# A change to a kernel

A Trainium2 kernel in Tile for eight cores. Each change is traced through the code before it is run; then its result is given, and at the end why.

## The inputs

From the reference program:

~~~python
kernel_name = 'mk_xattn_seq_d2_seqx_r2_433d2f'
~~~

The reference program's inputs, by name, type and shape, before any split over the cores:

~~~text
x: bfloat16 [4, 1024, 512]
ctx_1024: bfloat16 [4, 1024, 512]
L0_xattn_Wq1: bfloat16 [16, 512, 32]
L0_xattn_Wk1: bfloat16 [16, 512, 32]
L0_xattn_Wv1: bfloat16 [16, 512, 32]
L0_xattn_Wq2: bfloat16 [16, 512, 32]
L0_xattn_Wk2: bfloat16 [16, 512, 32]
L0_xattn_Wv2: bfloat16 [16, 512, 32]
L0_xattn_ln1_g: bfloat16 [512]
L0_xattn_ln1_b: bfloat16 [512]
L0_xattn_ln2_g: bfloat16 [512]
L0_xattn_ln2_b: bfloat16 [512]
L0_xattn_ln3_g: bfloat16 [512]
L0_xattn_ln3_b: bfloat16 [512]
L0_xattn_fc1_w: bfloat16 [512, 512]
L0_xattn_fc1_b: bfloat16 [512]
L0_xattn_fc2_w: bfloat16 [512, 512]
L0_xattn_fc2_b: bfloat16 [512]
~~~

## The kernel

This version passes the check below. Parts that the changes do not touch are left out, as marked.

~~~python
import numpy as np
import ml_dtypes
import concourse.bass as bass
import concourse.tile as tile
from concourse import mybir
from concourse.masks import make_identity
from concourse.libnrt import PhysicalAddress, get_dma_mask_from_physical, logical_to_physical_core_id
from concourse.kernels.custom_comms.operand import DstId, remote_transfer
BF = mybir.dt.bfloat16
F32 = mybir.dt.float32
ALU = mybir.AluOpType
ACTF = mybir.ActivationFunctionType
AX = mybir.AxisListType
H, D, DK, S, B = 16, 512, 32, 1024, 4
EPS = 1e-5
NPT = 16
PVLAG = 7
GROUPS = [list(range(8))]
# ... lines 19 to 23 left out
def _consts():
# ... lines 25 to 30 left out
    tkey = np.zeros((3, S), np.float32)
# ... lines 32 to 40 left out
    for cp in range(2):
        for m in range(4):
            tidx2[:, cp * 4 + m] = 256 * m + 2 * p + cp
    tkey[2] = tidx2.T.reshape(-1)
    return diag.astype(ml_dtypes.bfloat16), tidx, tidx2, tkey, tq
def kernel(tc, ins, outs):
    nc = tc.nc
    x, ctx = ins["x"], ins["ctx_1024"]
    W = {k: ins["L0_xattn_" + k] for k in (
        "Wq1", "Wk1", "Wv1", "Wq2", "Wk2", "Wv2", "ln1_g", "ln1_b", "ln2_g", "ln2_b",
# ... lines 51 to 62 left out
    from contextlib import ExitStack
    PE, ACT, DVE, POOL = (mybir.EngineType.PE, mybir.EngineType.Activation,
                          mybir.EngineType.DVE, mybir.EngineType.Pool)
    with ExitStack() as es:
        cp = es.enter_context(tc.tile_pool(name="const", bufs=1))
        big = es.enter_context(tc.tile_pool(name="big", bufs=1))
        stg = es.enter_context(tc.tile_pool(name="stg", bufs=3))
        ptp = es.enter_context(tc.tile_pool(name="pt", bufs=NPT))
        wk = es.enter_context(tc.tile_pool(name="wk", bufs=2))
        sm = es.enter_context(tc.tile_pool(name="sm", bufs=3))
        psp = es.enter_context(tc.tile_pool(name="ps", bufs=1, space=bass.MemoryType.PSUM))
        es.enter_context(tc.manual_schedule(engines={PE, ACT, DVE, POOL}))
        def bank(b, shape, dtype=F32):
            two = int(np.prod(shape[1:])) * (2 if dtype == BF else 4) > 2048
            return psp.tile(shape, dtype, name="bk%d%s" % (b, "w" if two else ""), offset=2048 * b)
        def pair_exchange(moves):
            dsts = [d for d, _ in moves]
            with tc.collective(replica_groups=GROUPS, shared_outs=dsts, sems=2) as cc:
                passed = cc.remote_sem_update_broadcast(cc.sems[1]).ins
                n = 0
                for arm in tc.SwitchCoreId([POOL], n=128):
# ... lines 84 to 87 left out
                    for d, s in moves:
                        cc.remote_dma_fused([remote_transfer(
                            dst_ids=[DstId(rid=pa.rid, pnc=pa.pnc)], dma_engine_mask=mask,
                            remote_sem=cc.sems[0].sem, src=s, dst=d)])
                cc.wait_inc(cc.sems[0], n, acquire=dsts)
                cc.wait_inc(cc.sems[1], passed.remote_sem_inc(), acquire=dsts)
        x_sb = big.tile([128, 8, D], BF, name="x_sb", tag="A")
# ... lines 95 to 98 left out
        def load_half(name, eng, pool, dst=None, which=None):
            t = pool.tile([128, 8, 4, DK], BF, name="wst" if pool is stg else "w_" + name) if dst is None else dst
            wv = W[name].rearrange("(c h) (p j) k -> c p h (j k)", c=2, p=128)
            eng.dma_start(out=t[:].rearrange("p h j k -> p h (j k)") if dst is None else t,
                          in_=wv[bass.ds(par if which is None else which, 1)].squeeze(0))
            return t
        def relayout(dst, src, eng=None):
            (eng or nc.vector).tensor_copy(dst.rearrange("p j (h k) -> p h j k", k=DK), src)
        wk1n = load_half("Wk1", nc.sync, stg)
        wq1n = load_half("Wq1", nc.scalar, stg)
        wv1 = load_half("Wv1", nc.sync, big)
        x0T = cp.tile([128, 4], BF, name="x0T")
        nc.scalar.dma_start(out=x0T[:], in_=x[0, 0].rearrange("(p j) -> p j", p=128))
        diag = cp.tile([128, 2, 128], BF, name="diag")
        nc.scalar.dma_start(out=diag[:], in_=diag_d[bass.ds(par, 1)].squeeze(0).rearrange("p q a i -> p q (a i)"))
        tidx = cp.tile([128, 8], F32, name="tidx")
        nc.scalar.dma_start(out=tidx[:], in_=tidx_d[bass.ds(par, 1)].squeeze(0))
        ctx_sb = big.tile([128, 2, 4, D], BF, name="ctx_sb")
        cv = ctx[0].rearrange("(m p two) d -> two p m d", p=128, two=2)
        for c in range(2):
            nc.sync.dma_start(out=ctx_sb[:, c], in_=cv[c])
        xo = big.tile([128, 4, D], BF, name="xo")
        xov = x[0].rearrange("(m p two) d -> two p m d", p=128, two=2)
        wk2n = load_half("Wk2", nc.sync, stg)
        wv2 = load_half("Wv2", nc.sync, big)
# ... lines 124 to 128 left out
        for nme in ("fc1_w", "fc2_w"):
            t = stg.tile([128, 4, D], BF, name="wst")
            nc.sync.dma_start(out=t[:], in_=W[nme].rearrange("(c p) i -> p c i", p=128))
            fcn.append(t)
        tidx2 = cp.tile([128, 8], F32, name="tidx2")
        nc.sync.dma_start(out=tidx2[:], in_=tidx2_d[:, :])
        cols = cp.tile([128, 5, 4], BF, name="cols")
        for i, (nme, pat) in enumerate((("fc1_b", "(c p) -> p c"), ("ln2_g", "(c p) -> p c"), ("ln2_b", "(c p) -> p c"),
                                        ("ln3_g", "(p c) -> p c"), ("ln3_b", "(p c) -> p c"))):
            nc.sync.dma_start(out=cols[:, i, :], in_=W[nme].rearrange(pat, p=128))
        bc = {}
        for nme in ("ln1_g", "ln1_b", "ln2_g", "ln2_b", "fc2_b", "ln3_g", "ln3_b"):
            t = cp.tile([128, D], BF, name="bc_" + nme)
            nc.sync.dma_start(out=t[:], in_=W[nme][:].partition_broadcast(128))
            bc[nme] = t
        ident = cp.tile([128, 128], BF, name="ident")
        make_identity(nc, ident[:])
        ones = cp.tile([128, 128], BF, name="ones")
        nc.vector.memset(ones[:], 1.0)
        mhalf = cp.tile([128, 1], F32, name="mhalf")
        nc.vector.memset(mhalf[:], -0.5)
        colf = cp.tile([128, 5, 4], F32, name="colf")
        def vcopy(o, i):
            nc.vector.tensor_copy(o, i)
        def acopy(o, i):
            nc.scalar.copy(o, i)
        K1T = big.tile([128, 2, S], BF, name="K1T")
        Q1T = big.tile([128, 2, 2, 512], BF, name="Q1T")
        V1 = big.tile([128, 8, 8, 33], BF, name="V1")
        xT = big.tile([128, 4, S], BF, name="xT", tag="E")
        wk1 = big.tile([128, 4, 256], BF, name="wk1")
        wq1 = big.tile([128, 4, 256], BF, name="wq1")
        wk2 = big.tile([128, 4, 256], BF, name="wk2")
        wq2 = big.tile([128, 4, 512], BF, name="wq2")
        ctxT = big.tile([128, 4, S], BF, name="ctxT")
        V2 = [big.tile([128, 8, 8, 33], BF, name="V2_%d" % i) for i in range(2)]
        lens = cp.tile([128, 2, H], F32, name="lens")
        dnx = [0]
        def dn(shape, dtype=F32):
            dnx[0] ^= 1
            return bank(6 + dnx[0], shape, dtype)
        def qcols(k, qs):
            return xT[:, k, :].rearrange("p (j two i) -> p j two i", two=2, i=64)[:, :, qs, :]
        def projT(dst, w, chunk, rhs_of_k, cpy, b=None):
            ps = dn([128, 512]) if b is None else bank(b, [128, 512])
# ... lines 174 to 176 left out
            cpy(dst, ps[:])
        def k1_half(chunk, half, cpy=vcopy, b=None):
            projT(K1T[:, chunk, half * 512:(half + 1) * 512], wk1, chunk,
                  lambda k: xT[:, k, half * 512:(half + 1) * 512], cpy, b)
        def q1_part(chunk, qs, part, cpy=vcopy, b=None):
            ps = dn([128, 256]) if b is None else bank(b, [128, 256])
# ... lines 183 to 186 left out
            cpy(Q1T[:, qs, chunk, 256 * part:256 * part + 256], ps[:])
        def q1_set(chunk, qs, cpy=vcopy, b=None):
            projT(Q1T[:, qs, chunk, :], wq1, chunk, lambda k: qcols(k, qs), cpy, b)
        def vproj2(dst, w, src, t, cpy=vcopy, b=None):
            ps = dn([128, 2, 256]) if b is None else bank(b, [128, 2, 256])
# ... lines 192 to 195 left out
            cpy(dst[:, t:t + 2, :, 0:32], ps[:].rearrange("p t (h k) -> p t h k", k=32))
        def block_q0(q0, name, n):
            bd = cp.tile([128, n, 4], BF, name="bd_" + name)
            nc.vector.memset(bd[:], 0.0)
            for j in range(4):
                vcopy(bd[32 * j:32 * j + 32, :, j], q0[32 * j:32 * j + 32, :])
# ... lines 202 to 207 left out
        def row0_count(ps, n, m1):
            nz = sm.tile([128, 8, H], F32, name="nz")[:, :, 0:n]
            nc.vector.tensor_scalar(nz, ps[:], 0.0, None, op0=ALU.not_equal)
            if m1 is not None:
                nc.vector.tensor_tensor(nz, nz, m1.unsqueeze(2).broadcast_to([128, 8, n]), op=ALU.mult)
            cnt = sm.tile([128, H], F32, name="cnt")[:, 0:n]
            nc.vector.tensor_reduce(cnt, nz.rearrange("p t h -> p h t"), axis=AX.X, op=ALU.add)
            cntb = sm.tile([128, H], BF, name="cntb")[:, 0:n]
            vcopy(cntb, cnt)
            return cntb
        def allsum(cntb, n, b=None):
            pl = dn([128, n]) if b is None else bank(b, [128, n])
            nc.tensor.matmul(pl[:], ones[:], cntb, start=True, stop=True)
            return pl
        def len_mask(pl, n, tix, ln):
            vcopy(ln, pl[:])
            vm = sm.tile([128, 8, H], F32, name="vm")[:, :, 0:n]
            nc.vector.tensor_tensor(vm, tix[:].unsqueeze(2).broadcast_to([128, 8, n]),
                                    ln.unsqueeze(1).broadcast_to([128, 8, n]), op=ALU.is_lt)
            return vm
        def mask_v(V, vm, h0, n, eng):
            eng.tensor_tensor(V[:, :, h0:h0 + n, :], V[:, :, h0:h0 + n, :],
                              vm.unsqueeze(3).broadcast_to([128, 8, n, 33]), op=ALU.mult)
        nc.gpsimd.memset(V1[:, :, :, 32], 1.0)
        nc.gpsimd.memset(V2[0][:, :, :, 32], 1.0)
        def x_tile(j, cpy):
            ps = bank((6, 7, 4, 5)[j % 4], [128, 4, 128], BF)
            for k in range(4):
                nc.tensor.transpose(ps[:, k, :], x_sb[:, j, k::4], ident[:])
            cpy(xT[:, :, j * 128:(j + 1) * 128], ps[:])
        for j in range(4):
            x_tile(j, acopy if j % 2 else vcopy)
        relayout(wk1[:], wk1n)
        relayout(wq1[:], wq1n)
        for j in range(4, 6):
            x_tile(j, acopy)
        k1_half(0, 0, acopy, 6)
        q1_part(0, 1, 0, vcopy, 7)
        k1_half(1, 0, acopy, 0)
        q1_part(1, 1, 0, vcopy, 1)
        for j in range(6, 8):
            x_tile(j, acopy if j == 6 else vcopy)
        q0ps = bank(5, [128, 2])
        q0 = cp.tile([128, 2], BF, name="q0")
        m0 = cp.tile([128, 4], F32, name="m0")
        def phase1_gen():
            for t in range(0, 8, 2):
                vproj2(V1, wv1, xT, t, vcopy)
                yield
                if t == 2:
# ... lines 258 to 261 left out
                    vcopy(q0[:], q0ps[:])
                    bd1 = block_q0(q0, "q1", 2)
            k1_half(0, 1)
            yield
            k1_half(1, 1)
            yield
            q1_part(0, 0, 0)
            q1_part(1, 0, 0)
            yield
            ps = dn([128, 8, 8])
            row0_energy(ps, lambda ch: K1T[:, ch], bd1, 2)
            cb = row0_count(ps, 8, None)
            yield
            q1_part(0, 1, 1)
            q1_part(1, 1, 1)
            pl = allsum(cb, 8)
            vm = len_mask(pl, 8, tidx, lens[:, 0, 0:8])
            for h0 in (0, 4):
                mask_v(V1, vm[:, :, h0:h0 + 4], h0, 4, nc.vector)
            yield
            q1_part(0, 0, 1)
            q1_part(1, 0, 1)
            yield
            for k in range(4):
                ps = dn([128, S], BF)
                for j in range(8):
                    nc.tensor.transpose(ps[:, j * 128:(j + 1) * 128], ctx_sb[:, j // 4, j % 4, k::4], ident[:])
                (acopy if k % 2 else vcopy)(ctxT[:, k, :], ps[:])
                if k == 1:
                    relayout(wk2[:], wk2n)
                if k == 3:
                    relayout(wq2[:], wq2n[:])
                    vcopy(colf[:], cols[:])
                yield
            for ch in range(2):
                for half in range(2):
                    projT(K2T[0][:, ch, half * 512:(half + 1) * 512], wk2, ch,
                          lambda k: ctxT[:, k, half * 512:(half + 1) * 512], acopy if half else vcopy)
                    yield
            for t in range(0, 8, 2):
                vproj2(V2[0], wv2, ctxT, t, vcopy)
                yield
            yield
            pair_exchange([(K2T[1], K2T[0]), (V2[1][:], V2[0][:])])
            yield
        fT = [big.tile([128, 4, D], BF, name="fT%d" % n) for n in range(2)]
        def fc_gen():
            for n in range(2):
                for i in range(4):
                    ps = bank(7, [128, 512], BF)
                    for o in range(4):
                        nc.tensor.transpose(ps[:, o * 128:(o + 1) * 128], fcn[n][:, o, i * 128:(i + 1) * 128], ident[:])
                    vcopy(fT[n][:, i, :], ps[:])
                    yield
        def step(g, n=1):
            for _ in range(n):
                if next(g, "end") == "end":
                    return False
            return True
        K2all = big.tile([128, 2, 2, S], BF, name="K2all", tag="A")
        K2T = [K2all[:, i] for i in range(2)]
        z1 = big.tile([128, 4, D], F32, name="z1", tag="C")
        zo = big.tile([128, 4, 256], F32, name="zo")
        zx = big.tile([128, 4, 256], BF, name="zx")
        zr = [big.tile([128, 2, 256], BF, name="zr%d" % i) for i in range(2)]
        Dall = big.tile([128, 2, 4, H], F32, name="Dall")
        pend = []
        pvt = {}
        def burst1(qs, m, ch, js):
            d = 64 if js[0] == 2 * m + 1 else 0
            n = 128 * len(js)
            tiles = [bank(2 * p, [128, 2, 512]) for p in range(2)]
            for i, j in enumerate(js):
# ... lines 335 to 340 left out
            for p in range(2):
# ... lines 342 to 344 left out
                nc.scalar.activation(pt[:, :, d:n], tiles[p][:, :, d:n], ACTF.Exp, scale=SCALE)
                if d:
                    nc.gpsimd.tensor_tensor(pt[:, :, 64:192], pt[:, :, 64:192],
                                            diag[:, qs].unsqueeze(1).broadcast_to([128, 2, 128]), op=ALU.mult)
                pts.append(pt)
            pend.append((qs, m, ch, js, pts))
        units = []
        for qs, m in ((1, 0), (1, 1), (0, 0), (0, 1), (1, 2), (1, 3), (0, 2), (0, 3)):
            for ch in range(2):
                if m < 2:
                    units.append((qs, m, ch, [1, 0] if m == 0 else [3, 2, 0, 1]))
                else:
                    units.append((qs, m, ch, [0, 1, 2, 3]))
                    units.append((qs, m, ch, [5, 4] if m == 2 else [7, 6, 4, 5]))
        def add_own(m, z1):
            cs = bass.ds(co, 256)
            nc.vector.scalar_tensor_tensor(z1[:, m, cs], zo[:, m, :], m0[:, m:m + 1], xo[:, m, cs],
                                           op0=ALU.mult, op1=ALU.add)
        def add_recv(m, z1):
            cs = bass.ds(cn, 256)
            nc.vector.scalar_tensor_tensor(z1[:, m, cs], zr[m // 2][:, m % 2, :], m0[:, m:m + 1], xo[:, m, cs],
                                           op0=ALU.mult, op1=ALU.add)
        co = nc.snap(par * 256)
        cn = nc.snap(npar * 256)
        def pv1(qs, m, ch, js, pts):
            first, last = js[0] in (0, 1, 3), js[0] == 2 * m + 1
            if ch == 0 and first:
                pvt[0] = bank(4 + m % 2, [128, 8, 33])
            pv = pvt[0]
            for r in range(4):
                for i, j in enumerate(js):
                    nc.tensor.matmul(pv[:, 4 * ch + r, :], pts[r // 2][:, r % 2, i * 128:(i + 1) * 128],
                                     V1[:, j, 4 * ch + r, :], start=(ch == 0 and r == 0 and first and i == 0),
                                     stop=(last and i == len(js) - 1), skip_group_check=True)
            if ch == 1 and last:
                dv = Dall[:, 0, m, 8 * qs:8 * qs + 8]
                vcopy(dv, pv[:, :, 32])
                ri = sm.tile([128, 8], F32, name="ri")
                nc.vector.reciprocal(ri[:], dv)
                nc.vector.tensor_tensor((zx if qs else zo)[:, m, :].rearrange("p (h k) -> p h k", k=32),
                                        pv[:, :, 0:32], ri[:].unsqueeze(2).broadcast_to([128, 8, 32]), op=ALU.mult)
                if qs == 0:
                    add_own(m, z1)
        def ln_stats(y):
            st = sm.tile([128, 6], F32, name="st")
            nc.vector.bn_stats(st[:], y)
            mv = sm.tile([128, 2], F32, name="mv")
            nc.vector.bn_aggr(mv[:], st[:])
            nc.vector.tensor_scalar(mv[:, 1:2], mv[:, 1:2], EPS, None, op0=ALU.add)
            rs = sm.tile([128, 1], F32, name="rs")
            nc.gpsimd.tensor_tensor(rs[:], mv[:, 1:2], mhalf[:], op=ALU.pow)
            return mv, rs
        def ln_apply(o, y, mv, rs, g, b):
            nc.vector.scalar_tensor_tensor(y, y, mv[:, 0:1], g, op0=ALU.subtract, op1=ALU.mult)
            nc.vector.scalar_tensor_tensor(o, y, rs[:], b, op0=ALU.mult, op1=ALU.add)
        def gain_bias(o, xh, g, b, eng):
            t = wk.tile([128, D], F32, name="gb")
            eng.tensor_tensor(t[:], xh[:], g, op=ALU.mult)
            eng.tensor_tensor(o[:], t[:], b, op=ALU.add)
        def transpose4(src_bf, strided, b):
            ps = bank(b, [128, 512], BF)
            for k in range(4):
                s = src_bf[:, k::4] if strided else src_bf[:, k * 128:(k + 1) * 128]
                nc.tensor.transpose(ps[:, k * 128:(k + 1) * 128], s, ident[:])
            return ps
        def evac_gb(ps, ig, name, engs):
            xt = wk.tile([128, 4, 128], BF, name=name)
            for k in range(4):
                src = ps[:, k * 128:(k + 1) * 128]
                if engs[k] == "A":
                    nc.scalar.activation(xt[:, k, :], src, ACTF.Identity, scale=colf[:, ig, k:k + 1],
                                         bias=colf[:, ig + 1, k:k + 1])
                else:
                    nc.vector.tensor_scalar(xt[:, k, :], src, colf[:, ig, k:k + 1], colf[:, ig + 1, k:k + 1],
                                            op0=ALU.mult, op1=ALU.add)
            return xt
        x1b = big.tile([128, 4, D], BF, name="x1b")
        mine = cp.tile([128, 8], BF, name="mine")
        m1o = cp.tile([128, 4], F32, name="m1o")
        Q2T = big.tile([128, 4, 512], BF, name="Q2T")
        def ln1(m, zt=None):
# ... lines 426 to 457 stand in the diff
            q02 = cp.tile([128, 2, 2], BF, name="q02")
            q0v = sel[:, 0, 4:8].rearrange("p (a c) -> p a c", a=2)
            vcopy(q02[:, 0, :], q0v[:, bass.ds(par, 1)].squeeze(1))
            vcopy(q02[:, 1, :], q0v[:, bass.ds(npar, 1)].squeeze(1))
            bd2 = block_q0(q02[:].rearrange("p a c -> p (a c)"), "q2", 4)
# ... lines 463 to 485 stand in the diff
            t = bank(2 * (scr[0] % 3), shape)
            scr[0] += 1
            return t
        z2s = {}
        pv2t = [None]
        def burst2(m, ch, half, mid):
            tiles = [next_sc([128, 2, 4, 128]) for _ in range(2)]
            kt = k2ch(ch)
            for tt in range(4):
                t = half * 4 + tt
                for r in range(4):
                    nc.tensor.matmul(tiles[r // 2][:, r % 2, tt, :], kt[32 * r:32 * r + 32, t * 128:(t + 1) * 128],
                                     Q2T[32 * r:32 * r + 32, ch, m * 128:(m + 1) * 128], start=True, stop=True)
            pts = []
            for p in range(2):
                pt = ptp.tile([128, 2, 4, 128], BF, name="pt")
                nc.scalar.activation(pt[:], tiles[p][:], ACTF.Exp, scale=SCALE)
                pts.append(pt)
                if p == 0:
                    for f in mid:
                        f()
            pend.append((m, ch, half, pts))
        def pv2(m, ch, half, pts):
            if ch % 2 == 0 and half == 0:
                pv2t[0] = bank(6, [128, 8, 33])
            pv = pv2t[0]
            for r in range(4):
                for tt in range(4):
                    t = half * 4 + tt
                    hh = 4 * (ch % 2) + r
                    nc.tensor.matmul(pv[:, hh, :], pts[r // 2][:, r % 2, tt, :], V2[ch // 2][:, t, hh, :],
                                     start=(hh == 0 and t == 0), stop=(t == 7), skip_group_check=True)
            if ch % 2 == 1 and half == 1:
                oc = ch // 2
                if oc == 0:
                    z2s[m] = wk.tile([128, D], F32, name="z2")
# ... lines 522 to 559 stand in the diff
                for i in range(4):
                    nc.tensor.matmul(ps[:, o * 128:(o + 1) * 128], fT[0][:, i, o * 128:(o + 1) * 128], xt[:, i, :],
# ... lines 562 to 625 stand in the diff
            dfl = Dall[:].rearrange("p a m h -> p (a m h)")
            nc.vector.tensor_scalar(lo[:], dfl, SAFE_LO, None, op0=ALU.is_ge)
# ... lines 628 to 633 stand in the diff
            bads = cp.tile([128, 8, 2], BF, name="bads")
            with tc.collective(replica_groups=GROUPS, shared_outs=[bads[:]], sems=1) as cc:
                (recv,) = cc.sems
# ... lines 637 to 643 stand in the diff
            nc.vector.tensor_reduce(fm[:], fps[:], axis=AX.X, op=ALU.max)
# ... lines 645 to 650 stand in the diff
            step(bg, 2 if sl < 6 else 1)
            while len(pend) > (LAG1 if sl < 10 else max(2, 16 - sl)):
                pv1(*pend.pop(0))
            if sl == 8:
                nc.vector.tensor_reduce(m0[:], xo[:], axis=AX.X, op=ALU.max, apply_absolute_value=True)
                nc.vector.tensor_scalar(m0[:], m0[:], 0.0, None, op0=ALU.is_gt)
            if sl == 9:
                pair_exchange([(zr[0][:], zx[:, 0:2])])
            if sl == 18:
                pair_exchange([(zr[1][:], zx[:, 2:4])])
            if 12 <= sl < 16:
                nc.gpsimd.tensor_scalar(bb[:, sl - 12, :], bc["fc2_b"][:], m0[:, sl - 12:sl - 11], None, op0=ALU.mult)
            if sl in (13, 15, 22):
# ... lines 664 to 707 stand in the diff
                nc.tensor.matmul(ps[:, half * 512:(half + 1) * 512], qt, kt[:, half * 512:(half + 1) * 512],
                                 start=True, stop=True)
            nc.vector.tensor_scalar(pen[:], tkey[:], lim, -3e38, op0=ALU.is_gt, op1=ALU.mult)
            if mrow is None:
                nc.vector.tensor_tensor(e[:], ps[:], pen[:], op=ALU.add)
            else:
                nc.vector.tensor_tensor(e[:], ps[:], mrow[:], op=ALU.mult)
                nc.vector.tensor_tensor(e[:], e[:], pen[:], op=ALU.add)
            nm = sm.tile([128, 1], F32, name="nm")
            nc.vector.tensor_reduce(nm[:], e[:], axis=AX.X, op=ALU.max, negate=True)
            nc.vector.tensor_scalar(nm[:], nm[:], float(SCALE), None, op0=ALU.mult)
            P = ptp.tile([128, S], BF, name="pt")
            den = sm.tile([128, 1], F32, name="rsum")
            nc.scalar.activation(P[:], e[:], ACTF.Exp, bias=nm[:], scale=SCALE, accum_out=den[:])
            pst = bank(7, [128, S], BF)
            for t in range(8):
                nc.tensor.transpose(pst[:, t * 128:(t + 1) * 128], P[:, t * 128:(t + 1) * 128], ident[:])
            PT = ptp.tile([128, S], BF, name="pt")
            vcopy(PT[:], pst[:])
            po = bank(6, [128, 33])
            for t in range(8):
                nc.tensor.matmul(po[:], PT[:, t * 128:(t + 1) * 128], vt(t), start=(t == 0), stop=(t == 7))
            nc.vector.reciprocal(den[:], den[:])
            nc.vector.tensor_scalar(z, po[:, 0:32], den[:], mk, op0=ALU.mult, op1=ALU.mult)
        flag = nc.values_load(flagi[0:1, 0:1], min_val=0, max_val=128)
        with tc.If(flag > 0):
            lenm = sm.tile([128, 2, H], F32, name="lenm")
            tq = sm.tile([128, 2, 4], F32, name="tq")
            nc.sync.dma_start(out=tq[:], in_=tq_d[bass.ds(par, 1)].squeeze(0))
            tkey = stg.tile([128, S], F32, name="wst")
            pen = stg.tile([128, S], F32, name="wst")
            mrow = stg.tile([128, S], F32, name="wst")
            e = big.tile([128, S], F32, name="e_max", tag="E")
            nc.sync.dma_start(out=tkey[:], in_=tkey_d[bass.ds(par, 1), :].squeeze(0).partition_broadcast(128))
            nc.vector.tensor_scalar(lenm[:, 0, 0:8], lens[:, 0, 0:8], -1.0, None, op0=ALU.add)
            z1s = big.tile([128, 4, D], F32, name="z1", tag="C")
            ga_tags[:] = "CCCC"
            for qs in (1, 0):
                for m in range(4):
                    for h in range(8):
                        ch, r = h // 4, h % 4
                        lim = sm.tile([128, 1], F32, name="nm1")
                        nc.vector.tensor_tensor(lim[:], tq[:, qs, m:m + 1], lenm[:, 0, h:h + 1], op=ALU.min)
                        attn_max(e, pen, Q1T[32 * r:32 * r + 32, qs, ch, m * 128:(m + 1) * 128],
                                 K1T[32 * r:32 * r + 32, ch], lambda t: V1[:, t, h, :], tkey, lim[:], None,
                                 (zx if qs else zo)[:, m, 32 * h:32 * h + 32], 1.0)
                if qs:
                    pair_exchange([(zr[0][:], zx[:, 0:2])])
                    pair_exchange([(zr[1][:], zx[:, 2:4])])
            for m in range(4):
# ... lines 758 to 766 stand in the diff
                dg = wk.tile([128, 128], BF, name="xh")
                nc.vector.tensor_scalar(dg[:], ident[:], m1k[:, t:t + 1], None, op0=ALU.mult)
                nc.tensor.matmul(ps[:, t * 128:(t + 1) * 128], ones[:], dg[:], start=True, stop=True)
            vcopy(mrow[:], ps[:])
            for t in range(0, 8, 2):
                vproj2(V2[0], wv2, ctxT, t, vcopy, 4)
            pair_exchange([(V2[1][:], V2[0][:])])
            for v in V2:
                nc.vector.tensor_tensor(v[:, :, :, 0:32], v[:, :, :, 0:32],
                                        m1k[:].unsqueeze(2).unsqueeze(3).broadcast_to([128, 8, 8, 32]), op=ALU.mult)
            nc.sync.dma_start(out=tkey[:], in_=tkey_d[2, :].partition_broadcast(128))
            nc.vector.tensor_scalar(lenm[:, 1, :], lens[:, 1, :], -1.0, None, op0=ALU.add)
            for m in range(4):
                z2s[m] = wk.tile([128, D], F32, name="z2")
                for oc in range(2):
                    zz = wk.tile([128, 8, 32], F32, name="zz")
                    for h in range(8):
                        ch, r = 2 * oc + h // 4, h % 4
                        attn_max(e, pen, Q2T[32 * r:32 * r + 32, ch, m * 128:(m + 1) * 128],
# ... lines 786 to 792 stand in the diff
~~~

## The check

Each version is built for the chip and then run in the instruction-level simulator with its race detector on. The run must end, and the outputs must be finite and agree with the reference within bounds. A version can fail by a data race, a semaphore race, a deadlock, NaN or inf, wrong values, a read of memory that it has not written, or a refusal by the build. The simulator fills memory that was never written with NaN and refuses most reads of bytes that still belong to an earlier tile. Tile gives a tile its slot at its first write; tiles of one tag take their slots in the order in which the code first writes them, while other ready work may be reordered; a deadlock over slots is found when the kernel is built.

## Change 1, to the kernel above

~~~diff
--- before.py
+++ after.py
@@ -426,32 +426,37 @@
             zt = z1 if zt is None else zt
             mv, rs = ln_stats(zt[:, m, :])
             ln_apply(x1b[:, m, :], zt[:, m, :], mv, rs, bc["ln1_g"][:], bc["ln1_b"][:])
-            nc.vector.tensor_reduce(m1o[:, m:m + 1], x1b[:, m, :], axis=AX.X, op=ALU.max, apply_absolute_value=True)
-        def q2(m):
+        def q2a(m):
             ps = transpose4(x1b[:, m, :], True, 7)
             xt = wk.tile([128, 4, 128], BF, name="xt")
-            acopy(xt[:], ps[:].rearrange("p (k t) -> p k t", k=4))
+            vcopy(xt[:], ps[:].rearrange("p (k t) -> p k t", k=4))
+            return xt
+        def q2b(m, xt, cpy):
             ps = bank(6, [128, 512])
             for ch in range(4):
                 for k in range(4):
                     nc.tensor.matmul(ps[:, ch * 128:(ch + 1) * 128], wq2[:, k, 128 * ch:128 * ch + 128], xt[:, k, :],
                                      start=(k == 0), stop=(k == 3))
-            vcopy(Q2T[:, :, m * 128:(m + 1) * 128], ps[:].rearrange("p (c t) -> p c t", c=4))
+            cpy(Q2T[:, :, m * 128:(m + 1) * 128], ps[:].rearrange("p (c t) -> p c t", c=4))
+        def find_m1():
+            nc.vector.tensor_reduce(m1o[:], x1b[:], axis=AX.X, op=ALU.max, apply_absolute_value=True)
+            nc.vector.tensor_scalar(m1o[:], m1o[:], 0.0, None, op0=ALU.is_gt)
         def k2ch(ch):
             return K2T[ch // 2][:, ch % 2]
-        extra = cp.tile([128, H], F32, name="extra")
         bb = cp.tile([128, 4, D], BF, name="bb")
         every = cp.tile([128, 8, 8], BF, name="every")
         m1k = cp.tile([128, 8], F32, name="m1k")
-        def share_row0():
-            nc.vector.tensor_scalar(m1o[:], m1o[:], 0.0, None, op0=ALU.is_gt)
-            vcopy(mine[:, 0:4], m1o[:])
+        def share_row0(with_m1):
+            if with_m1:
+                vcopy(mine[:, 0:4], m1o[:])
+            else:
+                nc.vector.memset(mine[:, 0:4], 1.0)
             vcopy(mine[:, 4:8], Q2T[:, :, 0])
             with tc.collective(replica_groups=GROUPS, shared_outs=[every[:]], sems=1) as cc:
                 (recv,) = cc.sems
                 inc = cc.remote_dma_broadcast_einops(every[:], mine[:], remote_sem=recv, repeat="R p f -> S p R f")
                 cc.wait_inc(recv, inc, acquire=[every[:]])
-        def cross_mask_gen():
+        def cross_lens_gen(with_m1):
             sel = cp.tile([128, 2, 8], BF, name="sel")
             vcopy(sel[:], every[:].rearrange("p (b c) f -> p b c f", c=2)[:, bass.ds(bat, 1)].squeeze(1))
             vcopy(m1k[:].rearrange("p (c m) -> p c m", c=2), sel[:, :, 0:4])
@@ -463,23 +468,13 @@
             yield
             ps = bank(7, [128, 8, H])
             row0_energy(ps, k2ch, bd2, 4)
-            cb = row0_count(ps, H, m1k[:])
+            cb = row0_count(ps, H, m1k[:] if with_m1 else None)
             yield
             pl = allsum(cb, H, 7)
             vm2 = len_mask(pl, H, tidx2, lens[:, 1, :])
-            kv = sm.tile([128, 8, H], F32, name="kv")
-            nc.vector.tensor_tensor(kv[:], vm2, m1k[:].unsqueeze(2).broadcast_to([128, 8, H]), op=ALU.mult)
-            for g, eng in ((0, nc.vector), (1, nc.gpsimd), (2, nc.vector), (3, nc.gpsimd)):
-                mask_v(V2[g // 2], kv[:, :, 4 * g:4 * g + 4], 4 * (g % 2), 4, eng)
-            ex = sm.tile([128, 8, H], F32, name="ex")
-            nc.vector.tensor_tensor(ex[:], vm2, kv[:], op=ALU.subtract)
-            exc = sm.tile([128, H], F32, name="exc")
-            nc.vector.tensor_reduce(exc[:], ex[:].rearrange("p t h -> p h t"), axis=AX.X, op=ALU.add)
-            excb = sm.tile([128, H], BF, name="excb")
-            vcopy(excb[:], exc[:])
-            yield
-            pse = allsum(excb[:], H, 7)
-            vcopy(extra[:], pse[:])
+            if not with_m1:
+                for g, eng in ((0, nc.vector), (1, nc.gpsimd), (2, nc.vector), (3, nc.gpsimd)):
+                    mask_v(V2[g // 2], vm2[:, :, 4 * g:4 * g + 4], 4 * (g % 2), 4, eng)
             yield
         scr = [0]
         def next_sc(shape):
@@ -522,38 +517,38 @@
                 po = wk.tile([128, 8, 33], F32, name="po")
                 vcopy(po[:], pv[:])
                 dsl = Dall[:, 1, m, 8 * oc:8 * oc + 8]
-                nc.vector.tensor_tensor(dsl, po[:, :, 32], extra[:, 8 * oc:8 * oc + 8], op=ALU.add)
+                vcopy(dsl, po[:, :, 32])
                 ri = sm.tile([128, 8], F32, name="ri2")
                 nc.vector.reciprocal(ri[:], dsl)
-                nc.vector.tensor_scalar(ri[:], ri[:], m1o[:, m:m + 1], None, op0=ALU.mult)
                 zz = wk.tile([128, 8, 32], F32, name="zz")
                 nc.vector.tensor_tensor(zz[:], po[:, :, 0:32], ri[:].unsqueeze(2).broadcast_to([128, 8, 32]), op=ALU.mult)
                 add2(m, oc, zz[:].rearrange("p h k -> p (h k)"))
-                if oc == 1:
-                    chains.append(post(m))
-                    if m == 3:
-                        chains.append(flag_gen())
         def add2(m, oc, zz):
             cs = bass.ds(cn if oc else co, 256)
             nc.vector.tensor_tensor(z2s[m][:, cs], zz, x1b[:, m, cs], op=ALU.add)
-        chains = []
         mids = []
         ga_tags = ["E", "C", "E", "C"]
-        def post(m):
-            tail = m == 3
-            reng = nc.vector if tail else nc.gpsimd
-            z2 = z2s[m]
-            mv, rs = ln_stats(z2[:])
-            xh = wk.tile([128, D], BF, name="xh")
-            nc.vector.tensor_scalar(xh[:], z2[:], mv[:, 0:1], rs[:], op0=ALU.subtract, op1=ALU.mult)
-            if not tail:
-                yield
-                yield
+        def norm(y, name):
+            mv, rs = ln_stats(y)
+            xh = wk.tile([128, D], BF, name=name)
+            nc.vector.tensor_scalar(xh[:], y, mv[:, 0:1], rs[:], op0=ALU.subtract, op1=ALU.mult)
+            return xh
+        def gather(ob, m, c0, n, tag):
+            ga = big.tile([128, 8, n], BF, name="ga%d" % n, tag=tag)
+            with tc.collective(replica_groups=GROUPS, shared_outs=[ga[:]], sems=1) as cc:
+                (recv,) = cc.sems
+                inc = cc.remote_dma_broadcast_einops(ga[:], ob, remote_sem=recv, repeat="R p f -> S p R f")
+                cc.wait_inc(recv, inc, acquire=[ga[:]])
+            nc.sync.dma_start(out=out.rearrange("b (m p c) d -> m p b c d", p=128, c=2)[m][:, :, :, c0:c0 + n],
+                              in_=ga[:].rearrange("p (b c) d -> p b c d", c=2))
+        def post(m, fast):
+            xh = norm(z2s[m][:], "xh")
+            yield "N2"
             ps = transpose4(xh, False, 7)
-            xt = evac_gb(ps, 1, "xt", "AVAV" if tail else "VVVV")
+            xt = evac_gb(ps, 1, "xt", "AVAV" if fast else "VVVV")
             x2b = wk.tile([128, D], BF, name="x2b")
-            gain_bias(x2b, xh, bc["ln2_g"][:], bb[:, m, :], reng)
-            yield
+            gain_bias(x2b, xh, bc["ln2_g"][:], bb[:, m, :], nc.gpsimd)
+            yield "T1"
             ps = bank(7, [128, 512])
             hT = wk.tile([128, 4, 128], BF, name="hT")
             for o in range(4):
@@ -562,64 +557,84 @@
                                      start=(i == 0), stop=(i == 3))
             for o in range(4):
                 src = ps[:, o * 128:(o + 1) * 128]
-                if tail and o % 2 == 0:
+                if fast and o % 2 == 0:
                     nc.scalar.activation(hT[:, o, :], src, ACTF.Relu, bias=colf[:, 0, o:o + 1])
                 else:
                     nc.vector.tensor_scalar(hT[:, o, :], src, colf[:, 0, o:o + 1], 0.0, op0=ALU.add, op1=ALU.max)
-            yield
+            yield "F1"
             ps2 = bank(7, [128, 512])
             for o in range(4):
                 nc.tensor.matmul(ps2[:], hT[:, o, :], fT[1][:, o, :], start=(o == 0), stop=(o == 3))
             y3 = wk.tile([128, D], F32, name="y3")
             nc.vector.scalar_tensor_tensor(y3[:], ps2[:], m0[:, m:m + 1], x2b[:], op0=ALU.mult, op1=ALU.add)
-            mv, rs = ln_stats(y3[:])
-            xh = wk.tile([128, D], BF, name="xh")
-            nc.vector.tensor_scalar(xh[:], y3[:], mv[:, 0:1], rs[:], op0=ALU.subtract, op1=ALU.mult)
-            if not tail:
-                yield
-                yield
+            xh = norm(y3[:], "xh")
+            yield "F2"
             ps = transpose4(xh, True, 7)
-            xt3 = evac_gb(ps, 3, "xt3", "AVAV" if tail else "VVVV")
+            xt3 = evac_gb(ps, 3, "xt3", "AVAV" if fast else "VVVV")
             x3 = wk.tile([128, D], BF, name="x3")
             gain_bias(x3, xh, bc["ln3_g"][:], bc["ln3_b"][:], nc.gpsimd)
-            yield
+            yield "T3"
             s1 = next_sc([128, S])
-            nm = sm.tile([128, 1], F32, name="nm")
+            nm = sm.tile([128, 2], F32, name="nm")
+            pr = wk.tile([128, S], BF, name="pr")
+            rsum = sm.tile([128, 2], F32, name="rsum")
             for half in range(2):
+                hs = slice(half * 512, half * 512 + 512)
                 for k in range(4):
-                    nc.tensor.matmul(s1[:, half * 512:(half + 1) * 512], xt3[:, k, :],
-                                     ctxT[:, k, half * 512:(half + 1) * 512], start=(k == 0), stop=(k == 3))
-            pr = wk.tile([128, S], BF, name="pr")
-            rsum = sm.tile([128, 1], F32, name="rsum")
-            nc.vector.tensor_reduce(nm[:], s1[:], axis=AX.X, op=ALU.max, negate=True)
-            mids.append(lambda: nc.scalar.activation(pr[:], s1[:], ACTF.Exp, bias=nm[:], accum_out=rsum[:]))
-            yield
-            if not tail:
-                yield
-            pst = bank(7, [128, S], BF)
-            for t in range(8):
-                nc.tensor.transpose(pst[:, t * 128:(t + 1) * 128], pr[:, t * 128:(t + 1) * 128], ident[:])
+                    nc.tensor.matmul(s1[:, hs], xt3[:, k, :], ctxT[:, k, hs], start=(k == 0), stop=(k == 3))
+                if fast:
+                    nc.vector.tensor_reduce(nm[:, half:half + 1], s1[:, hs], axis=AX.X, op=ALU.max, negate=True)
+            if fast:
+                nc.vector.tensor_tensor(nm[:, 0:1], nm[:, 0:1], nm[:, 1:2], op=ALU.min)
+                for half in range(2):
+                    hs = slice(half * 512, half * 512 + 512)
+                    nc.scalar.activation(pr[:, hs], s1[:, hs], ACTF.Exp, bias=nm[:, 0:1],
+                                         accum_out=rsum[:, half:half + 1])
+                nc.vector.tensor_tensor(rsum[:, 0:1], rsum[:, 0:1], rsum[:, 1:2], op=ALU.add)
+            else:
+                nc.vector.tensor_reduce(nm[:, 0:1], s1[:], axis=AX.X, op=ALU.max, negate=True)
+                mids.append(lambda: nc.scalar.activation(pr[:], s1[:], ACTF.Exp, bias=nm[:, 0:1],
+                                                         accum_out=rsum[:, 0:1]))
+            yield "S"
             pT = wk.tile([128, S], BF, name="pT")
-            vcopy(pT[:], pst[:])
-            yield
+            if fast:
+                for half in range(2):
+                    pst = bank(6 + half, [128, 512], BF)
+                    for t in range(4):
+                        c = half * 512 + t * 128
+                        nc.tensor.transpose(pst[:, t * 128:(t + 1) * 128], pr[:, c:c + 128], ident[:])
+                    (acopy if half else vcopy)(pT[:, half * 512:half * 512 + 512], pst[:])
+            else:
+                pst = bank(7, [128, S], BF)
+                for t in range(8):
+                    nc.tensor.transpose(pst[:, t * 128:(t + 1) * 128], pr[:, t * 128:(t + 1) * 128], ident[:])
+                vcopy(pT[:], pst[:])
+            rr = sm.tile([128, 1], F32, name="rr")
+            nc.vector.reciprocal(rr[:], rsum[:, 0:1])
+            yield "PT"
+            ob = wk.tile([128, D], BF, name="ob")
+            if fast:
+                for c in range(2):
+                    cs = slice(c * 256, c * 256 + 256)
+                    ps3 = bank(2 * c, [128, 256])
+                    for t in range(8):
+                        nc.tensor.matmul(ps3[:], pT[:, t * 128:(t + 1) * 128], ctx_sb[:, t // 4, t % 4, cs],
+                                         start=(t == 0), stop=(t == 7))
+                    oh = wk.tile([128, 256], BF, name="oh")
+                    nc.vector.scalar_tensor_tensor(oh[:], ps3[:], rr[:], x3[:, cs], op0=ALU.mult, op1=ALU.add)
+                    gather(oh[:], m, c * 256, 256, "A" if c else "C")
+                yield "V"
+                return
             ps3 = bank(7, [128, 512])
             for t in range(8):
+                if t == 4:
+                    yield "Va"
                 nc.tensor.matmul(ps3[:], pT[:, t * 128:(t + 1) * 128], ctx_sb[:, t // 4, t % 4, :],
                                  start=(t == 0), stop=(t == 7))
-            rr = sm.tile([128, 1], F32, name="rr")
-            nc.vector.reciprocal(rr[:], rsum[:])
-            ob = wk.tile([128, D], BF, name="ob")
             nc.vector.scalar_tensor_tensor(ob[:], ps3[:], rr[:], x3[:], op0=ALU.mult, op1=ALU.add)
-            if not tail:
-                yield
-            ga = big.tile([128, 8, D], BF, name="ga", tag=ga_tags[m])
-            with tc.collective(replica_groups=GROUPS, shared_outs=[ga[:]], sems=1) as cc:
-                (recv,) = cc.sems
-                inc = cc.remote_dma_broadcast_einops(ga[:], ob[:], remote_sem=recv, repeat="R p f -> S p R f")
-                cc.wait_inc(recv, inc, acquire=[ga[:]])
-            nc.sync.dma_start(out=out.rearrange("b (m p c) d -> m p b c d", p=128, c=2)[m],
-                              in_=ga[:].rearrange("p (b c) d -> p b c d", c=2))
-            yield
+            yield "Vb"
+            gather(ob[:], m, 0, D, ga_tags[m])
+            yield "G"
         flagi = cp.tile([128, 1], mybir.dt.int32, name="flagi")
         def flag_gen():
             lo = sm.tile([128, 128], F32, name="lo")
@@ -628,6 +643,9 @@
             nc.vector.scalar_tensor_tensor(lo[:], dfl, SAFE_HI, lo[:], op0=ALU.is_le, op1=ALU.mult)
             okm = sm.tile([128, 1], F32, name="okm")
             nc.vector.tensor_reduce(okm[:], lo[:], axis=AX.X, op=ALU.min)
+            okm1 = sm.tile([128, 1], F32, name="okm1")
+            nc.vector.tensor_reduce(okm1[:], m1o[:], axis=AX.X, op=ALU.min)
+            nc.vector.tensor_tensor(okm[:], okm[:], okm1[:], op=ALU.mult)
             bad = cp.tile([128, 2], BF, name="bad")
             nc.vector.tensor_scalar(bad[:], okm[:].broadcast_to([128, 2]), 0.5, None, op0=ALU.is_lt)
             yield
@@ -637,7 +655,6 @@
                 inc = cc.remote_dma_broadcast_einops(bads[:], bad[:], remote_sem=recv, repeat="R p f -> S p R f")
                 cc.wait_inc(recv, inc, acquire=[bads[:]])
             yield
-            yield
             fps = bank(6, [128, 16])
             nc.tensor.matmul(fps[:], ones[:], bads[:].rearrange("p r f -> p (r f)"), start=True, stop=True)
             fm = sm.tile([128, 1], F32, name="fm")
@@ -645,6 +662,7 @@
             vcopy(flagi[:], fm[:])
             yield
         bg = phase1_gen()
+        lensg = cross_lens_gen(False)
         LAG1 = 6
         for sl, u in enumerate(units):
             burst1(*u)
@@ -664,44 +682,75 @@
                 m = {13: 0, 15: 1, 22: 2}[sl]
                 add_recv(m, z1)
                 ln1(m)
+            if sl in (15, 17):
+                xt_ = q2a((sl - 15) // 2)
             if sl in (16, 18):
-                q2((sl - 16) // 2)
+                q2b((sl - 16) // 2, xt_, acopy)
+            if sl == 19:
+                share_row0(False)
+            if sl > 20:
+                step(lensg)
         while step(bg):
             pass
         while pend:
             pv1(*pend.pop(0))
         add_recv(3, z1)
         ln1(3)
-        def bubble_gen():
-            share_row0()
-            yield
-            q2(2)
-            yield
-            q2(3)
-            yield
-            yield from fcg
-            yield from cross_mask_gen()
+        def early_gen():
+            yield from lensg
+            xt = q2a(2)
+            yield
+            q2b(2, xt, vcopy)
+            yield
+            xt = q2a(3)
+            yield
+            q2b(3, xt, vcopy)
+            yield
             for m in range(4):
                 nc.gpsimd.tensor_tensor(bb[:, m, :], bb[:, m, :], bc["ln2_b"][:], op=ALU.add)
-        fcg = fc_gen()
-        bg = bubble_gen()
+            yield from fc_gen()
+            find_m1()
+        bg = early_gen()
+        plan = {}
+        for m, slots in enumerate(((9, 11, 12, 13, 15, 16, 18, 19, 20, 21), (17, 19, 21, 22, 24, 25, 27, 30, 31, 32),
+                                   (25, 27, 28, 29))):
+            for st in slots:
+                plan.setdefault(st, []).insert(0, m)
+        chain = [post(m, False) for m in range(3)] + [post(3, True)]
         for sl in range(32):
             mid, mids = mids, []
             burst2(sl // 8, (sl % 8) // 2, sl % 2, mid)
-            step(bg, 2 if sl < 6 else 1)
-            lag = PVLAG if sl < 10 else max(1, PVLAG - (sl - 9))
+            step(bg)
+            lag = 2 if sl >= 5 else 7
             while len(pend) > lag:
                 pv2(*pend.pop(0))
-            chains = [c for c in chains if step(c)]
-        while step(bg):
-            pass
+            for m in plan.get(sl, ()):
+                step(chain[m])
+        step(bg)
         while pend:
             pv2(*pend.pop(0))
-        while chains:
-            for f in mids:
-                f()
-            mids = []
-            chains = [c for c in chains if step(c)]
+        def run(m, n=1):
+            step(chain[m], n)
+            while mids:
+                mids.pop(0)()
+        fl = flag_gen()
+        run(3)
+        run(1)
+        run(2)
+        run(2)
+        run(3)
+        run(3)
+        run(2)
+        run(3)
+        step(fl)
+        run(2, 2)
+        step(fl)
+        run(3)
+        run(2)
+        run(3)
+        step(fl)
+        run(3)
+        run(3)
         def attn_max(e, pen, qt, kt, vt, tkey, lim, mrow, z, mk):
             ps = bank(0, [128, S])
             for half in range(2):
@@ -758,9 +807,10 @@
                 add_own(m, z1s)
                 add_recv(m, z1s)
                 ln1(m, z1s)
-                q2(m)
-            share_row0()
-            for _ in cross_mask_gen():
+                q2b(m, q2a(m), vcopy)
+            find_m1()
+            share_row0(True)
+            for _ in cross_lens_gen(True):
                 pass
             ps = bank(0, [128, S])
             for t in range(8):
@@ -786,7 +836,7 @@
                                  k2ch(ch)[32 * r:32 * r + 32], lambda t: V2[oc][:, t, h, :], tkey,
                                  lenm[:, 1, 8 * oc + h:8 * oc + h + 1], mrow, zz[:, h, :], m1o[:, m:m + 1])
                     add2(m, oc, zz[:].rearrange("p h k -> p (h k)"))
-                g = post(m)
+                g = post(m, False)
                 while step(g):
                     while mids:
                         mids.pop(0)()
~~~

### Trace

1. The diff, hunk by hunk:
 - `q2` becomes `q2a` (bank 7, `xt`, DVE copy) and `q2b` (bank 6, `Q2T`). The `m1o` reduction moves into `find_m1`.
 - `share_row0(with_m1)` fills `mine` with ones or with `m1o`, then broadcasts into `every`. `cross_lens_gen(with_m1)` reads `every`, `K2T` and `V2`, and drops `kv`, `ex` and `extra`.
 - `pv2` no longer adds `extra` or multiplies by `m1o`, and no longer creates chains.
 - `norm` and `gather(ob, m, c0, n, tag)` are new. `gather` allocates `ga512` or `ga256` in pool `big` under a tag handed in.
 - `post(m, fast)` yields at named stages. The fast arm splits into halves on banks 6 and 7, then 0 and 2, and gathers twice with tags "C" and "A".
 - `flag_gen` also folds in `m1o`.
 - The unit loop gains `q2a`/`q2b`, `share_row0(False)` and `step(lensg)`. The burst loop gets `plan`, and the tail gets `run`.
 - The fallback under `tc.If(flag > 0)` calls `find_m1`, `share_row0(True)`, `cross_lens_gen(True)` and `post(m, False)`.

2. Does `lensg` read K2 and Q2 before they exist? `units` has 8 entries for m<2 and 16 for m>=2, so sl runs 0..23. `phase1_gen` has 4+2+1+1+1+1+4+4+4+1+1 = 24 yields. Two steps per slot for sl 0..5 give 12, so the 24th resume, which holds `pair_exchange([(K2T[1], K2T[0]), ...])`, falls at sl 17. `share_row0(False)` at sl 19 copies `Q2T[:, :, 0]`, written by `q2b(0, ...)` at sl 16. `step(lensg)` runs at sl 21, 22 and 23: `sel` and `bd2` first, then energy and count, then `mask_v` on `V2`. `early_gen` begins with `yield from lensg`, which ends the generator. Producers come first, so this closes.

3. Is `m1o` written before it is read on the fast path? `find_m1()` sits at the end of `early_gen`: about three two-yield groups, then eight `fc_gen` yields, then `find_m1`. One step per burst over 32 bursts plus one reaches it. `flag_gen` runs only in the tail and reads `m1o[:]` after that. `mine[:, 0:4]` is a memset of 1.0 when `with_m1` is False, so `every` is fully written. Closed.

4. Do the post chains start before `z2s[m]` is complete? At sl >= 5 the lag is 2, so at sl 9 bursts 0..7 have passed `pv2`, and `post(0)` starts at 9. Bursts 8..15 are through by 17, where `post(1)` starts, and 16..23 by 25, where `post(2)` starts. The last m has its last `pv2` calls in `while pend`, before `run(3)`. Closed.

5. Is `pr` read before the deferred Exp is issued? Chain 0 reaches "S" at slot 16 and appends to `mids`; `burst2` at 17 runs it; "PT" is at 18. Chain 1 has "S" at 25, the mid at 26 and "PT" at 27. Chain 2 reaches "S" in `run(2)`, and `run` empties `mids` at once. `s1` takes one of three score slots; the next burst takes the other two, and the mid runs inside that burst. Closed.

6. Does every chain finish? Chain 1 has slots 17..31 plus the entry 32 outside `range(32)`, that is nine steps, and `run(1)` is the tenth, "G". Chain 2 has four slots, then `run(2)` twice, once, `run(2, 2)` and a last once, giving 4+6 = 10. Chain 3 gets `run(3)` eight times: N2, T1, F1, F2, T3, S, PT, V. So the eighth call does execute the fast arm with both gathers.

7. Are the fast arm's operands legal? `pst = bank(6 + half, [128, 512], BF)` is 1 KiB in one bank; `ps3 = bank(2 * c, [128, 256])` is 1 KiB fp32 in banks 0 and 2. The Trainium skill's PSUM page limits one matmul output to one bank, and both fit. PSUM is read by VectorE and ScalarE only; `gain_bias` on GpSimd reads SBUF `xh`, `t` and `bb`. `nm` takes the minimum of two negated maxima, which is the negated overall maximum. `rsum` sums the two halves before `rr`. Closed.

8. Do the gather slots exist when they are asked for? Pool `big` has `bufs=1`, so each tag is one slot.
 - Tag "E" holds `xT`; its printed reads are V1, K1T and Q1T projections in phase 1. `post(0)` and `post(2)` use it afterwards, and `e` follows in the fallback.
 - Tag "C" holds `z1`, last read in `ln1(3)`; the fallback makes a fresh `z1s`. `ga512` of m=1 and the c=0 `ga256` follow in code order.
 - Tag "A" holds `x_sb` and then `K2all = big.tile([128, 2, 2, S], BF, name="K2all", tag="A")`, with `K2T = [K2all[:, i] for i in range(2)]`.

9. The new line is `gather(oh[:], m, c * 256, 256, "A" if c else "C")`. For c=1 it allocates `ga256` [128, 8, 256] BF, 4096 bytes, in tag "A", and its first write is the remote broadcast issued from the last `run(3)`. Is `K2all` dead by then? `burst2` reads `kt = k2ch(ch)` up to sl 31, which is earlier. But the fallback, later in the code, reads it too: `for _ in cross_lens_gen(True)` runs `row0_energy(ps, k2ch, bd2, 4)`, and `attn_max` is given `k2ch(ch)[32 * r:32 * r + 32]`. `k2ch` returns `K2T[ch // 2][:, ch % 2]`, the same tile.

10. Could a line rewrite K2 in a new tile inside the fallback? It recomputes `V2[0]` and exchanges `V2[1]`, and calls `ga_tags[:] = "CCCC"`; nothing there assigns `K2T` or allocates another `K2all`. The part of the code between the last `run(3)` and those reads is printed, so no left-out line intervenes. The question stays open as a fault.

11. Following it: the release of `K2all` depends on all its accessors, those inside the `If` included, whether or not the flag is set at run time. `ga256` in tag "A" can get the slot only after that release. Its write and its `cc.wait_inc` stand before the `If` in the code, and the engines PE, ACT, DVE and POOL are under `manual_schedule`, so their order is the code's. The Pool work for the gather waits for the release, the release waits for the `If` body, and that body's Pool work, such as `ln_stats` and the exchanges, comes after the gather. That is a cycle over a slot, independent of timing.

12. Remaining place: `wk` tags with two slots. In the tail `xh` of chain 2 (F2 at slot 29) and `xh` of chain 3 (N2) are both live; the next `xh`, from chain 3's F2, comes after `run(2)` T3 and chain 3's T1 have read theirs. Closed. The space total falls, as `kv`, `ex` and `extra` go and `oh` adds 1 KiB.

13. Weighing: the numerics, banks and generator counts hold. The one fault is tag "A", taken by the c=1 gather while `K2all` still has readers in the fallback. It is certain on every schedule and met while the slots are allocated, ahead of any run. The forecast is a slot deadlock reported by the build.

Verdict before the run: it deadlocks (chance of passing: 5 in 100).

### Result

The version deadlocked.

~~~text
concourse.bass_interp.DeadlockException: Deadlock detected!
Tile ga256_4122 (needed by I-4123, InstRemoteDMABroadcastHostgenTriggerAnt from kernel.py::538) is waiting for a slot of tag 'A' of pool 'big' (bufs=1); all of that tag's slots are held by K2all_340.
If the tiles on a line above must be live at the same time, raise bufs= for their tag or give some of them another tag.
Core 0, ins I-4124, InstRegisterAlu from kernel.py::538 deadlocked waiting for instruction I-4123, InstRemoteDMABroadcastHostgenTriggerAnt from kernel.py::538 to start in instruction I-4124
Core 0, ins I-4125, InstRemoteDMABroadcastHostgenTriggerAnt from kernel.py::540 deadlocked waiting for instruction I-4123, InstRemoteDMABroadcastHostgenTriggerAnt from kernel.py::538 to complete in instruction I-4125
Core 0, ins I-4125, InstRemoteDMABroadcastHostgenTriggerAnt from kernel.py::540 deadlocked waiting for instruction I-4124, InstRegisterAlu from kernel.py::538 to start in instruction I-4125
Core 0, ins I-4126, InstRemoteWaitInc from kernel.py::541 deadlocked waiting for instruction I-4125, InstRemoteDMABroadcastHostgenTriggerAnt from kernel.py::540 to complete in instruction I-4126
Core 0, ins I-4126, InstRemoteWaitInc from kernel.py::541 deadlocked waiting for instruction I-4123, InstRemoteDMABroadcastHostgenTriggerAnt from kernel.py::538 to start in instruction I-4126
Core 0, ins I-4127, InstDMACopy from kernel.py::542 deadlocked waiting for instruction I-4126, InstRemoteWaitInc from kernel.py::541 to complete in instruction I-4127
Core 0, ins I-4129, InstTensorLoad from kernel.py::781 deadlocked waiting for instruction I-4126, InstRemoteWaitInc from kernel.py::541 to start in instruction I-4129
Core 0, ins I-4142, BassTileConditionalBlock from kernel.py::782 deadlocked waiting for instruction I-4127, InstDMACopy from kernel.py::542 to complete in instruction I-4142
[cut]
~~~

## Trying a fix

Steps 9 to 11 found it: ga256_4122, needed by I-4123, is the c=1 gather asking for pool 'big' tag 'A', and holder K2all_340 is the K2 tile the fallback still reads. Tag "E" suits: its previous ga512 (m=2) ends with its output DMA.

~~~diff
--- before.py
+++ after.py
@@ -623,5 +623,5 @@
                     oh = wk.tile([128, 256], BF, name="oh")
                     nc.vector.scalar_tensor_tensor(oh[:], ps3[:], rr[:], x3[:, cs], op0=ALU.mult, op1=ALU.add)
-                    gather(oh[:], m, c * 256, 256, "A" if c else "C")
+                    gather(oh[:], m, c * 256, 256, "E" if c else "C")
                 yield "V"
                 return
~~~

Tags "C" and "E" then hold only ga512 tiles whose output DMAs precede the If, and z1s and e come later. K2all keeps tag "A" for the fallback. ga256 needs 4 KiB of the 8 KiB slot, so space does not grow. The two halves keep separate slots. A race or a semaphore fault behind the build deadlock remains possible, since no run has started yet, but the counts and bank orders recounted hold. Chance of passing: 82 in 100.

The patched version was refused by the build.

~~~text
ValueError: Unable to balance aps with more than 3 dims for APs out and ga256_4105 with shapes [128, 4, 2, 256] and [128, 8, 1, 256]; aps [[1024, 128], [524288, 4], [512, 2], [1, 256]] and [[2048, 128], [256, 8], [1, 1], [1, 256]]
Generated at kernel.py:542
ant_traceback:   File "test.py", line 546, in test_kernel
_ret = kernel(tc, ins, outs)
File "kernel.py", line 753, in kernel
run(3)
File "kernel.py", line 733, in run
step(chain[m], n)
File "kernel.py", line 318, in step
if next(g, "end") == "end":
File "kernel.py", line 625, in post
gather(oh[:], m, c * 256, 256, "E" if c else "C")
File "kernel.py", line 542, in gather
nc.sync.dma_start(out=out.rearrange("b (m p c) d -> m p b c d", p=128, c=2)[m][:, :, :, c0:c0 + n],
[cut]
~~~

### A second try, on top of the first

The tag 'A' deadlock is gone; the build now reaches a refusal that it hid. The message names kernel.py:542, the output dma_start in gather, with ga256_4105. At n = 512 the steps of c (512) and d (1) merge into runs of 1024 elements, so partitions, b and the run make three dims. At n = 256 a run of 256 under a c step of 512 cannot merge: out needs [128, 4, 2, 256], four dims, against the three allowed. The change set this off by calling gather with halves, and both halves have it. The repair has to give each DMA three dims while keeping the halves. One DMA per c does so in gather itself, for every caller: both sides become [128, 4, n]. The traceback is cut after line 542.

~~~diff
--- before.py
+++ after.py
@@ -540,6 +540,7 @@
                 inc = cc.remote_dma_broadcast_einops(ga[:], ob, remote_sem=recv, repeat="R p f -> S p R f")
                 cc.wait_inc(recv, inc, acquire=[ga[:]])
-            nc.sync.dma_start(out=out.rearrange("b (m p c) d -> m p b c d", p=128, c=2)[m][:, :, :, c0:c0 + n],
-                              in_=ga[:].rearrange("p (b c) d -> p b c d", c=2))
+            for i in range(2):
+                nc.sync.dma_start(out=out.rearrange("b (m p c) d -> m p b c d", p=128, c=2)[m][:, :, i, c0:c0 + n],
+                                  in_=ga[:].rearrange("p (b c) d -> p b c d", c=2)[:, :, i, :])
         def post(m, fast):
             xh = norm(z2s[m][:], "xh")
~~~

Each DMA has partitions, four b and one run of n, so three dims on both sides: out steps 1024, 524288, 1 and ga steps 8n, 2n, 1. The two values of i cover all eight rows of ga once, and their output bytes are disjoint. There are now 10 output DMAs in the fast path instead of 5, and both readers of a ga must finish before its slot passes on. A race or wrong values remain possible, since no version has run yet. Chance of passing: 83 in 100.

The patched version passed the check.

The first try was refused by the build and never ran, but the message no longer names a slot; the second passes in the simulator, not on a chip. The patch cures both faults. The price is order: the c=1 half waits for the m=2 store, and full-width stores, already legal, are split too; a branch on `n` would spare them. "hold only ga512 tiles" is false: `xT`, `z1` and `ga256` use those tags. "no version has run yet" is false for the first kernel.

## Why change 1 failed

By the code and the first message, a one-slot tag cannot go to a new tile while a later instruction in the code still uses the old one, even in an arm that may be skipped. By the second message, a DMA whose two sides need more than three dims once mergeable ones are joined is refused. The first kernel was protected from both: its gathers used `ga_tags`, only "E" and "C", and stored the full width D, so that c and d merged.

On a chip. The build stops while the instructions are being ordered, so no program exists and nothing reaches a chip.

The trace in hindsight. Steps 8 to 11 decided the deadlock, and the first message bears out their tag, tile and holder. Step 11 closed the cycle through Pool order inside the `If` body. The message prints a different link, the conditional block waiting for the store I-4127; Pool order remains an unshown extra.

Step 3 is false where it counts "about three two-yield groups": after `lensg` there are two, four yields, so `find_m1` is reached on the 13th step, at sl 12. Its conclusion stands.

Step 13's "The one fault is tag "A"" is false: the half-width store in `gather` was a second fault. Step 7 checked the engine operands of the fast arm but not the dims of that store.

The patched version passed, so the generator counts, banks and `wk` slots closed in steps 2 to 7 and 12 showed no fault in the simulator.

To carry over. When a change gives a new tile a tag of a one-slot pool, find the tile now holding it and search all later code, conditional fallback arms and views under other names included, for a read or a write of that tile. When a change narrows a slice that a DMA moves, recount the dims that no longer merge.
